# A change to a kernel

A Trainium2 kernel in Tile for eight cores. Each change is traced through the code before it is run; then its result is given, and at the end why.

## The inputs

From the reference program:

~~~python
kernel_name = 'mk_xattn_ffn_d1_seqx_r2_837a37'
~~~

The reference program's inputs, by name, type and shape, before any split over the cores:

~~~text
x: bfloat16 [4, 1024, 1024]
ctx_1024: bfloat16 [4, 1024, 512]
L0_xattn_in_proj_w: bfloat16 [1024, 512]
L0_xattn_conv_w: bfloat16 [1024, 4]
L0_xattn_conv_b: bfloat16 [1024]
L0_xattn_x_proj_w: bfloat16 [64, 1024]
L0_xattn_dt_proj_w: bfloat16 [1024, 32]
L0_xattn_dt_proj_b: bfloat16 [1024]
L0_xattn_A_log: bfloat16 [1024, 16]
L0_xattn_D: bfloat16 [1024]
L0_ffn_switch_w: bfloat16 [8, 1048576]
L0_ffn_switch_b: bfloat16 [8]
L0_ffn_w1: bfloat16 [8, 64, 64]
L0_ffn_b1: bfloat16 [8, 64]
L0_ffn_w2: bfloat16 [8, 64, 64]
L0_ffn_b2: bfloat16 [8, 64]
L0_ffn_w3: bfloat16 [1024, 1024]
L0_ffn_b3: bfloat16 [1024]
~~~

## The kernel

This version passes the check below. Lines that stand in the diff are not repeated here, as marked.

~~~python
# ... lines 1 to 4 stand in the diff
dt = mybir.dt
AF = mybir.ActivationFunctionType
ALU = mybir.AluOpType
AX = mybir.AxisListType
G = [list(range(8))]
M8 = ("core_a", "core_b", "hbm")
# ... lines 11 to 30 stand in the diff
    es = ExitStack()
# ... lines 32 to 102 stand in the diff
                nc.vector.bn_stats(st[:, i, :], v)
            mv = work.tile([128, 2], f32, name="mv" + tag)
            nc.vector.bn_aggr(mv[:], st[:].rearrange("p a b -> p (a b)"))
            r = work.tile([128, 3], f32, name="r" + tag)
            nc.vector.tensor_scalar(r[:, 0:1], mv[:, 1:2], 1e-5, None, ALU.add)
# ... lines 108 to 193 stand in the diff
        b3r = const.tile([1, 1024], bf, name="b3r")
        ones1 = const.tile([1, 128], bf, name="ones1")
# ... lines 196 to 203 stand in the diff
            nc.vector.memset(onesf[:], 1.0)
            nc.sync.dma_start(b3r[:], ins["L0_ffn_b3"].unsqueeze(0))
# ... lines 206 to 257 stand in the diff
                nc.tensor.matmul(lg[32 * g:32 * g + 32, 0:256], xn[:, i * 32:(i + 1) * 32], sw[:, :, i * 32:(i + 1) * 32],
                                 start=(i < 4), stop=(i >= 28), tile_position=(0, 32 * g))
            lm = work.tile([128, 8, 32], f32, name="lm")
# ... lines 261 to 273 stand in the diff
            nc.vector.tensor_reduce(lo[:], pl[:, 0:64].rearrange("p (r e) -> p e r", r=8), AX.X, ALU.add)
            nc.vector.tensor_tensor(lo[:], lo[:], swb[:], ALU.add)
            mx = work.tile([128, 8], f32, name="mx")
            nc.vector.max(mx[:], lo[:])
            ix = work.tile([128, 8], dt.uint32, name="ix")
            nc.vector.max_index(ix[:], mx[:], lo[:])
            ng = work.tile([128, 1], f32, name="ng")
            nc.vector.tensor_scalar(ng[:], mx[:, 0:1], -1.0, None, ALU.mult)
            pe = work.tile([128, 8], f32, name="pe")
            se = work.tile([128, 1], f32, name="se")
            nc.scalar.activation(pe[:], mx[:], AF.Exp, bias=ng[:], accum_out=se[:])
            nc.vector.reciprocal(se[:], se[:])
            gt = work.tile([128, 2], f32, name="gt")
            nc.vector.tensor_scalar(gt[:], pe[:, 0:2], se[:], None, ALU.mult)
            pidx = [nc.tensor.value_load(ix[0:1, k:k + 1], min_val=0, max_val=7) for k in range(2)]
            aidx = [nc.scalar.value_load(ix[0:1, k:k + 1], min_val=0, max_val=7) for k in range(2)]
            W2g = work.tile([128, 2, 128], bf, name="W2g")
            b2s = work.tile([128, 2], f32, name="b2s")
            for k in range(2):
# ... lines 293 to 312 stand in the diff
                nc.tensor.matmul(p[:], ones1[:], b3r[:, h * 512:(h + 1) * 512], start=False, stop=False)
# ... lines 314 to 332 stand in the diff
~~~

## The check

Each version is built for the chip and then run in the instruction-level simulator with its race detector on. The run must end, and the outputs must be finite and agree with the reference within bounds. A version can fail by a data race, a semaphore race, a deadlock, NaN or inf, wrong values, a read of memory that it has not written, or a refusal by the build. The simulator fills memory that was never written with NaN and refuses most reads of bytes that still belong to an earlier tile. Tile gives a tile its slot at its first write; tiles of one tag take their slots in the order in which the code first writes them, while other ready work may be reordered; a deadlock over slots is found when the kernel is built.

## Change 1, to the kernel above

~~~diff
--- before.py
+++ after.py
@@ -1,4 +1,3 @@
-import numpy as np
 from concourse import mybir
 import concourse.bass as bass
 from concourse.masks import make_identity
@@ -11,20 +10,13 @@
 def input_shard_spec():
     return {
         "x": (None, M8, None),
-        "L0_xattn_in_proj_w": (M8, None),
-        "L0_xattn_conv_w": (M8, None),
-        "L0_xattn_conv_b": (M8,),
-        "L0_xattn_x_proj_w": (None, M8),
-        "L0_xattn_dt_proj_w": (M8, None),
-        "L0_xattn_dt_proj_b": (M8,),
-        "L0_xattn_A_log": (M8, None),
-        "L0_xattn_D": (M8,),
+        "L0_xattn_A_log": (None, M8),
         "L0_ffn_switch_w": (None, M8),
     }
 def kernel(tc, ins, outs):
     nc = tc.nc
     bf, f32 = dt.bfloat16, dt.float32
-    NB, L, NS = 4, 1024, 16
+    NB = 4
     out = outs[0]
     ins = {k: v[tuple(slice(None) for _ in v.shape)] for k, v in ins.items()}
     from contextlib import ExitStack
@@ -32,71 +24,118 @@
     with es:
         P = lambda name, bufs, **k: es.enter_context(tc.tile_pool(name=name, bufs=bufs, **k))
         const = P("const", 1)
+        one = P("one", 1)
         work = P("work", 2)
-        scan = P("scan", 3)
-        one = P("one", 1)
-        bcp = P("bcp", 3)
-        psp = P("psp", 6, space=bass.MemoryType.PSUM)
-        psy = P("psy", 2, space=bass.MemoryType.PSUM)
+        ddp = P("ddp", 3)
+        gatp = P("gatp", 4)
+        yrp = P("yrp", 2)
+        dap = P("dap", 3)
+        prp = P("prp", 2)
+        gen = P("gen", 2, space=bass.MemoryType.PSUM)
+        dbp = P("dbp", 2, space=bass.MemoryType.PSUM)
+        ysp = P("ysp", 1, space=bass.MemoryType.PSUM)
         dram = P("dram", 1, space=bass.MemoryType.DRAM)
-        def ps(n=512, d=f32):
-            return psp.tile([128, n], d, name="ps", tag="ps")
-        cnt = [0]
-        def exchange(dst, src, **kw):
-            with tc.collective(replica_groups=G, shared_outs=[dst], sems=1) as cc:
-                (recv,) = cc.sems
-                inc = cc.remote_dma_broadcast_einops(dst, src, remote_sem=recv, **kw)
-                cc.wait_inc(recv, inc, acquire=[dst])
+        es.enter_context(tc.manual_schedule(engines={mybir.EngineType.Pool}))
+        def ps(d=f32):
+            return gen.tile([128, 512 if d == f32 else 1024], d, name="ps", tag="ps")
+        flip = [0]
+        def ps0(d=f32):
+            flip[0] += 1
+            if flip[0] % 2:
+                return ps(d)
+            t = dbp.tile([128, 1024], f32, name="db", tag="db")
+            if d == f32:
+                return t[:, 0:512]
+            return t[:].bitcast(bf)[:, 0:1024]
+        ev = [0]
+        def evac(o, i):
+            ev[0] += 1
+            if ev[0] % 2:
+                nc.scalar.copy(o, i)
+            else:
+                nc.vector.tensor_copy(o, i)
+        pid_s = nc.sync.partition_id()
+        pid_t = nc.tensor.partition_id()
+        bigA = one.tile([128, 8192], bf, name="bigA", tag="bigA")
+        ipT = bigA[:, 0:4096].rearrange("p (k e) -> p k e", k=4)
+        cdiag = bigA[:, 4096:8192].rearrange("p (e j c) -> p e j c", e=8, j=4)
+        ipn_t = yrp.tile([128, 4096], bf, name="yr", tag="yr")
+        ipn = ipn_t[:].rearrange("p (e d) -> p e d", e=8)
+        ipv = ins["L0_xattn_in_proj_w"].rearrange("(e p) d -> p e d", p=128)
+        def load_ctx(bs):
+            nb = len(bs)
+            t = one.tile([128, 8192], bf, name="bigB", tag="bigB")
+            cN = t[:, 0:1536].rearrange("p (b d) -> p b d", b=3)[:, 0:nb, :]
+            cH = t[:, 1536:3072].rearrange("p (b d) -> p b d", b=3)[:, 0:nb, :]
+            cT = t[:, 3072:3072 + 4 * nb * 131].rearrange("p (k b l) -> p k b l", k=4, b=nb)
+            xin = t[:, 4644:4644 + 8 * nb * 131].rearrange("p (e b l) -> p e b l", e=8, b=nb)
+            for i, b in enumerate(bs):
+                nc.sync.dma_start(cN[:, i, :], ins["ctx_1024"][b, bass.ds(pid_s * 128, 128), :])
+            for i, b in enumerate(bs):
+                nc.sync.dma_start(cH[0:3, i, :], ins["ctx_1024"][b, bass.ds((pid_s * 128 + 1021) % 1024, 3), :])
+            return cN, cH, cT, xin
+        for q in range(4):
+            nc.scalar.dma_start(ipn[:, 2 * q:2 * q + 2, :], ipv[:, 2 * q:2 * q + 2, :])
+        ctx0 = load_ctx([0])
         ident = const.tile([128, 128], bf, name="ident")
         make_identity(nc, ident[:])
-        ctxN0 = None
-        def load_ctx(b):
-            t = one.tile([128, 8, 512], bf, name="ctxN")
-            v = ins["ctx_1024"][b].rearrange("(t p) d -> p t d", p=128)
-            for q in range(4):
-                nc.sync.dma_start(t[:, 2 * q:2 * q + 2, :], v[:, 2 * q:2 * q + 2, :])
-            return t
-        ipw = const.tile([128, 512], bf, name="ipw")
-        nc.scalar.dma_start(ipw[:], ins["L0_xattn_in_proj_w"][:, :])
-        ctx0 = load_ctx(0)
-        small = const.tile([128, 4 + 32 + 16], bf, name="small")
-        nc.scalar.dma_start(small[:, 0:4], ins["L0_xattn_conv_w"][:, :])
-        nc.scalar.dma_start(small[:, 4:36], ins["L0_xattn_dt_proj_w"][:, :])
-        nc.scalar.dma_start(small[:, 36:52], ins["L0_xattn_A_log"][:, :])
-        vec = const.tile([128, 3], bf, name="vec")
-        nc.scalar.dma_start(vec[:, 0:1], ins["L0_xattn_conv_b"].unsqueeze(1))
-        nc.scalar.dma_start(vec[:, 1:2], ins["L0_xattn_dt_proj_b"].unsqueeze(1))
-        nc.scalar.dma_start(vec[:, 2:3], ins["L0_xattn_D"].unsqueeze(1))
-        xpw = const.tile([64, 128], bf, name="xpw")
-        nc.scalar.dma_start(xpw[:], ins["L0_xattn_x_proj_w"][:, :])
+        sml = const.tile([128, 8, 4 + 32 + 2 + 2], bf, name="sml")
+        nc.scalar.dma_start(sml[:, :, 0:4], ins["L0_xattn_conv_w"].rearrange("(e p) j -> p e j", p=128))
+        nc.scalar.dma_start(sml[:, :, 4:36], ins["L0_xattn_dt_proj_w"].rearrange("(e p) j -> p e j", p=128))
+        nc.scalar.dma_start(sml[:, :, 36:38], ins["L0_xattn_A_log"].rearrange("(e p) j -> p e j", p=128))
+        row8 = const.tile([16, 128], bf, name="row8")
+        nc.scalar.dma_start(row8[0:8, :], ins["L0_xattn_conv_b"].rearrange("(e p) -> e p", p=128))
+        nc.scalar.dma_start(row8[8:16, :], ins["L0_xattn_D"].rearrange("(e p) -> e p", p=128))
+        xpn_t = one.tile([128, 1024], bf, name="w3n", tag="w3n")
+        xpn = xpn_t[0:64, :]
+        nc.sync.dma_start(xpn, ins["L0_xattn_x_proj_w"][:, :])
+        dtT = const.tile([33, 1024], bf, name="dtT")
+        nc.sync.dma_start(dtT[32:33, :], ins["L0_xattn_dt_proj_b"].unsqueeze(0))
         xt = const.tile([128, 4, 1024], bf, name="xt")
         for b in range(NB):
             nc.scalar.dma_start(xt[:, b, :], ins["x"][b])
-        smf = const.tile([128, 4 + 3], f32, name="smf")
-        nc.vector.tensor_copy(smf[:, 0:4], small[:, 0:4])
-        nc.vector.tensor_copy(smf[:, 4:7], vec[:])
-        convb, dtb, Dv = smf[:, 4:5], smf[:, 5:6], smf[:, 6:7]
-        Aneg = const.tile([128, 16], f32, name="Aneg")
-        nc.scalar.activation(Aneg[:], small[:, 36:52], AF.Exp)
+        selt = const.tile([3, 8, 3], bf, name="selt")
+        nc.vector.memset(selt[:], 0.0)
+        nc.vector.tensor_copy(selt[:, 1:8, :], ident[0:3, 0:3].unsqueeze(1).broadcast_to([3, 7, 3]))
+        sel2 = const.tile([2, 2, 128], bf, name="sel2")
+        nc.vector.tensor_copy(sel2[:], ident[0:2, 0:2].unsqueeze(2).broadcast_to([2, 2, 128]))
+        smf = const.tile([128, 8, 6], f32, name="smf")
+        nc.vector.tensor_copy(smf[:, :, 0:4], sml[:, :, 0:4])
+        p = ps0(bf)
+        nc.tensor.transpose(p[:, 0:16], row8[:], ident[0:16, 0:16])
+        nc.vector.tensor_copy(smf[:, :, 4:6], p[:, 0:16].rearrange("p (j e) -> p e j", j=2))
+        Aneg = const.tile([128, 8, 2], f32, name="Aneg")
+        nc.scalar.activation(Aneg[:], sml[:, :, 36:38], AF.Exp)
         nc.vector.tensor_scalar(Aneg[:], Aneg[:], -1.0, None, ALU.mult)
-        cdiag = const.tile([128, 5, 128], bf, name="cdiag")
-        for j in range(4):
-            nc.vector.tensor_scalar(cdiag[:, j, :], ident[:], smf[:, j:j + 1], None, ALU.mult)
-        nc.vector.tensor_scalar(cdiag[:, 4, :], ident[:], Dv, None, ALU.mult)
-        p = ps(1024, bf)
-        ipT = const.tile([128, 4, 128], bf, name="ipT")
         for k in range(4):
-            nc.tensor.transpose(p[:, k * 128:(k + 1) * 128], ipw[:, k * 128:(k + 1) * 128], ident[:])
-        nc.vector.tensor_copy(ipT[:].rearrange("p a b -> p (a b)"), p[:, 0:512])
-        p = ps(1024, bf)
-        nc.tensor.transpose(p[:, 0:64], xpw[:], ident[0:64, 0:64])
-        nc.tensor.transpose(p[0:32, 128:256], small[:, 4:36], ident[:])
-        xpT = const.tile([128, 64], bf, name="xpT")
-        nc.vector.tensor_copy(xpT[:], p[:, 0:64])
-        dtT = const.tile([32, 128], bf, name="dtT")
-        nc.vector.tensor_copy(dtT[:], p[0:32, 128:256])
-        mhalf = const.tile([128, 4], f32, name="mhalf")
+            p = ps0(bf)
+            for e in range(8):
+                nc.tensor.transpose(p[:, e * 128:(e + 1) * 128], ipn[:, e, k * 128:(k + 1) * 128], ident[:])
+            evac(ipT[:, k, :], p[:, 0:1024])
+        for e in range(8):
+            for j in range(4):
+                if j < 3:
+                    nc.vector.tensor_scalar(cdiag[:, e, j, :], ident[:], smf[:, e, j:j + 1], None, ALU.mult)
+                else:
+                    nc.gpsimd.tensor_scalar(cdiag[:, e, j, :], ident[:], smf[:, e, j:j + 1], 1.0, ALU.mult, ALU.mult)
+        p = ps0(bf)
+        xpT = const.tile([128, 8, 64], bf, name="xpT")
+        for e in range(8):
+            nc.tensor.transpose(p[:, e * 64:(e + 1) * 64], xpn[:, e * 128:(e + 1) * 128], ident[0:64, 0:64])
+        evac(xpT[:].rearrange("p a b -> p (a b)"), p[:, 0:512])
+        p = ps0(bf)
+        for e in range(8):
+            nc.tensor.transpose(p[0:32, e * 128:(e + 1) * 128], sml[:, e, 4:36], ident[:])
+        evac(dtT[0:32, :], p[0:32, 0:1024])
+        diagD = const.tile([128, 8, 128], bf, name="diagD")
+        for e in range(8):
+            nc.gpsimd.tensor_scalar(diagD[:, e, :], ident[:], smf[:, e, 5:6], 1.0, ALU.mult, ALU.mult)
+        mhalf = const.tile([128, 1], f32, name="mhalf")
         nc.vector.memset(mhalf[:], -0.5)
+        u = const.tile([128, 8, 4, 128], bf, name="u")
+        dd = [None] * NB
+        gat = {}
+        diagB, Cb, BTf, crec = {}, {}, {}, {}
         def ln_stats(views, tag):
             st = work.tile([128, 2, 6], f32, name="st" + tag)
             for i, v in enumerate(views):
@@ -108,86 +147,141 @@
             nc.gpsimd.tensor_tensor(r[:, 1:2], r[:, 0:1], mhalf[:, 0:1], ALU.pow)
             nc.vector.scalar_tensor_tensor(r[:, 2:3], mv[:, 0:1], -1.0, r[:, 1:2], ALU.mult, ALU.mult)
             return r[:, 1:2], r[:, 2:3]
-        sz = const.tile([128, 4, 1024], bf, name="sz")
-        def make_sz(b):
-            rs, nm = ln_stats([xt[:, b, 0:512], xt[:, b, 512:1024]], "z")
-            nc.scalar.activation(sz[:, b, :], xt[:, b, :], AF.Silu, bias=nm, scale=rs)
-        bcd = [dram.tile([32, 1024], bf, name=f"bcd{b}") for b in range(NB)]
-        def prep(b, ctxN):
-            ctxT = one.tile([128, 4, 1024], bf, name="ctxT")
+        def prep(bs, bufs4, pp, chunk):
+            cN, cH, cT, xin = bufs4
+            nb = len(bs)
+            b0 = bs[0]
+            W = nb * 128
             for k in range(4):
-                p = ps(1024, bf)
-                for t in range(8):
-                    nc.tensor.transpose(p[:, t * 128:(t + 1) * 128], ctxN[:, t, k * 128:(k + 1) * 128], ident[:])
-                if k % 2 == 0:
-                    nc.scalar.copy(ctxT[:, k, :], p[:])
+                p = pp()
+                pv = p[:, 0:nb * 131].rearrange("p (b l) -> p b l", b=nb)
+                for i in range(nb):
+                    nc.tensor.matmul(pv[:, i, 3:131], cN[:, i, k * 128:(k + 1) * 128], ident[:], start=True, stop=True)
+                    nc.tensor.matmul(pv[:, i, 0:3], cH[0:3, i, k * 128:(k + 1) * 128],
+                                     selt[:].rearrange("p a b -> p (a b)")[:, bass.ds(pid_t * 3, 3)], start=True, stop=True)
+                evac(cT[:, k, :, :], pv)
+            yield
+            uv = u[:, :, b0:b0 + nb, :]
+            for e in range(8):
+                p = pp()
+                pv = p[:, 0:nb * 131]
+                for k in range(4):
+                    nc.tensor.matmul(pv, ipT[:, k, e * 128:(e + 1) * 128], cT[:, k, :, :].rearrange("p b l -> p (b l)"), start=(k == 0), stop=(k == 3))
+                evac(xin[:, e, :, :].rearrange("p b l -> p (b l)"), pv)
+                if e % chunk == chunk - 1:
+                    yield
+            for e in range(8):
+                p = pp()
+                pv = p[:, 0:W].rearrange("p (b l) -> p b l", b=nb)
+                for j in range(4):
+                    nc.tensor.matmul(pv, cdiag[:, e, j, :], xin[:, e, :, j:j + 128], start=(j == 0), stop=(j == 3))
+                nc.scalar.activation(uv[:, e, :, :], pv, AF.Silu, bias=smf[:, e, 4:5])
+                if e % chunk == chunk - 1 and e < 7:
+                    yield
+            p = pp()
+            for e in range(8):
+                nc.tensor.matmul(p[0:64, 0:W].rearrange("p (b l) -> p b l", b=nb), xpT[:, e, :], uv[:, e, :, :], start=(e == 0), stop=(e == 7))
+            xdt = one.tile([33, W], bf, name="xdt", tag="xdt%d" % nb)
+            xdc = one.tile([64, nb, 128], bf, name="xdc", tag="xdc%d" % nb)
+            nc.scalar.copy(xdt[0:32, :], p[0:32, 0:W])
+            nc.vector.memset(xdt[32:33, :], 1.0)
+            nc.vector.tensor_copy(xdc[32:64, :, :].rearrange("p b l -> p (b l)"), p[32:64, 0:W])
+            p = pp()
+            for i in range(nb):
+                for e in range(8):
+                    nc.tensor.matmul(p[:, i * 32:i * 32 + 16], uv[:, e, i, :], xpT[:, e, 32:48], start=(e == 0), stop=(e == 7))
+            BTs = one.tile([128, nb, 16], bf, name="BTs", tag="BTs%d" % nb)
+            nc.vector.tensor_copy(BTs[:], p[:, 0:nb * 32].rearrange("p (b n) -> p b n", n=32)[:, :, 0:16])
+            yield
+            BTr = one.tile([128, nb, 8, 2], bf, name="BTr", tag="BTr%d" % nb)
+            cr = one.tile([2, nb, 8, 128], bf, name="crec") if nb == 1 else dram.tile([2, nb, 8, 128], bf, name="crecd")
+            yield "want"
+            with tc.collective(replica_groups=G, shared_outs=[BTr[:], cr[:]], sems=2) as cc:
+                yield "in"
+                s0, s1 = cc.sems
+                i0 = cc.remote_dma_broadcast_einops(BTr[:], BTs[:], remote_sem=s0, rearrange="R p b (S j) -> S p b R j")
+                i1 = cc.remote_dma_broadcast_einops(cr[:], xdc[48:64, :, :], remote_sem=s1, rearrange="R (S j) b f -> S j b R f")
+                cc.wait_inc(s0, i0, acquire=[BTr[:]])
+                cc.wait_inc(s1, i1, acquire=[cr[:]])
+            BF = one.tile([128, nb, 8, 2], f32, name="BTf", tag="BTf%d" % nb)
+            for i, b in enumerate(bs):
+                dd[b] = ddp.tile([128, 8, 2, 128], bf, name="dd", tag="dd")
+                crec[b] = cr[:, i, :, :]
+                BTf[b] = BF[:, i, :, :]
+            eg = 4 if nb == 1 else 1
+            du = one.tile([128, 8, 3, 128], bf, name="du", tag="du")
+            for e0 in range(0, 8, eg):
+                p = pp()
+                for e in range(e0, e0 + eg):
+                    nc.tensor.matmul(p[:, (e - e0) * W:(e - e0 + 1) * W], dtT[:, e * 128:(e + 1) * 128], xdt[:, :], start=True, stop=True)
+                if nb == 1:
+                    nc.scalar.activation(dd[b0][:, e0:e0 + 4, 0, :], p[:, 0:512].rearrange("p (e l) -> p e l", e=4), AF.Softplus)
                 else:
-                    nc.scalar.copy(ctxT[:, k, :], p[:])
-            xin = work.tile([128, 1028], bf, name="xin")
-            nc.vector.memset(xin[:, 0:4], 0.0)
-            for h in range(2):
-                p = ps()
-                for k in range(4):
-                    nc.tensor.matmul(p[:], ipT[:, k, :], ctxT[:, k, h * 512:(h + 1) * 512], start=(k == 0), stop=(k == 3))
-                nc.scalar.copy(xin[:, 4 + h * 512:4 + (h + 1) * 512], p[:])
-            u = work.tile([128, 1024], bf, name="u")
-            xd_part = one.tile([64, 1024], bf, name="xdp")
-            for h in range(2):
-                p = ps()
-                for j in range(4):
-                    nc.tensor.matmul(p[:], cdiag[:, j, :], xin[:, 1 + j + h * 512:1 + j + h * 512 + 512], start=(j == 0), stop=(j == 3))
-                nc.scalar.activation(u[:, h * 512:(h + 1) * 512], p[:], AF.Silu, bias=convb)
-            for h in range(2):
-                p = ps()
-                nc.tensor.matmul(p[0:64, :], xpT[:], u[:, h * 512:(h + 1) * 512], start=True, stop=True)
-                nc.scalar.copy(xd_part[:, h * 512:(h + 1) * 512], p[0:64, :])
-            rec = one.tile([64, 8, 128], bf, name="xrec")
-            exchange(rec[:], xd_part[:].rearrange("p (s f) -> p s f", s=8), rearrange="R p S f -> S p R f")
-            p = ps()
+                    dl = work.tile([128, 3, 128], bf, name="dl")
+                    nc.scalar.activation(dl[:], p[:, 0:W].rearrange("p (b l) -> p b l", b=3), AF.Softplus)
+                    nc.vector.tensor_tensor(du[:, e0, :, :], dl[:], uv[:, e0, :, :], ALU.mult)
+                    for i, b in enumerate(bs):
+                        nc.gpsimd.tensor_copy(dd[b][:, e0, 0, :], dl[:, i, :])
+                    if e0 % chunk == chunk - 1:
+                        yield
+            for i, b in enumerate(bs):
+                for hh in range(2):
+                    sl = slice(4 * hh, 4 * hh + 4)
+                    if nb == 1:
+                        nc.vector.tensor_tensor(du[:, sl, 0, :], dd[b][:, sl, 0, :], uv[:, sl, 0, :], ALU.mult)
+                    p = ps(bf) if nb > 1 else ps0(bf)
+                    for e in range(4 * hh, 4 * hh + 4):
+                        nc.tensor.transpose(p[:, e * 128:(e + 1) * 128], du[:, e, i, :], ident[:])
+                    nc.scalar.copy(dd[b][:, sl, 1, :], p[:, hh * 512:hh * 512 + 512].rearrange("p (e l) -> p e l", e=4))
+                yield
+            nc.vector.tensor_copy(BF[:], BTr[:])
+        def bc_setup(b):
+            diagB[b] = work.tile([128, 2, 8, 128], bf, name="diagB")
             for r in range(8):
-                nc.tensor.matmul(p[0:64, 0:128], ident[0:64, 0:64], rec[:, r, :], start=(r == 0), stop=(r == 7))
-            xs = work.tile([64, 128], bf, name="xs")
-            nc.scalar.copy(xs[:], p[0:64, 0:128])
-            xd = work.tile([64, 8, 128], bf, name="xd")
-            exchange(xd[:], xs[:], repeat="R p f -> S p R f")
-            xdf = xd[:].rearrange("p s f -> p (s f)")
-            nc.sync.dma_start(bcd[b][:], xdf[32:64, :])
-            delta = work.tile([128, 1024], bf, name="delta")
-            for h in range(2):
-                p = ps()
-                nc.tensor.matmul(p[:], dtT[:], xdf[0:32, h * 512:(h + 1) * 512], start=True, stop=True)
-                nc.scalar.activation(delta[:, h * 512:(h + 1) * 512], p[:], AF.Softplus, bias=dtb)
-            du = work.tile([128, 1024], bf, name="du")
-            nc.vector.tensor_tensor(du[:], delta[:], u[:], ALU.mult)
-            return u, delta, du
-        def scan_stage(b, u, delta, du):
-            py = [psy.tile([128, 512], f32, name=f"py{h}", tag="py") for h in range(2)]
-            for h in range(2):
-                nc.tensor.matmul(py[h][:], cdiag[:, 4, :], u[:, h * 512:(h + 1) * 512], start=True, stop=False)
-            for n in range(NS):
-                if n % 2 == 0:
-                    Bb = bcp.tile([128, 2, 1024], bf, name="Bb")
-                    nc.sync.dma_start(Bb[:], bcd[b][n:n + 2, :].unsqueeze(0).broadcast_to([128, 2, 1024]))
-                    Cb = bcp.tile([128, 2, 1024], bf, name="Cb")
-                    nc.sync.dma_start(Cb[:], bcd[b][16 + n:16 + n + 2, :].unsqueeze(0).broadcast_to([128, 2, 1024]))
-                dA = scan.tile([128, 1024], f32, name="dA")
-                nc.scalar.activation(dA[:], delta[:], AF.Exp, scale=Aneg[:, n:n + 1])
-                db = scan.tile([128, 1024], bf, name="db")
-                nc.vector.tensor_tensor(db[:], du[:], Bb[:, n % 2, :], ALU.mult)
-                hh = scan.tile([128, 1024], bf, name="hh")
-                nc.vector.tensor_tensor_scan(hh[:], dA[:], db[:], 0.0, ALU.mult, ALU.add)
-                pr = scan.tile([128, 1024], bf, name="pr")
-                nc.gpsimd.tensor_tensor(pr[:], hh[:], Cb[:, n % 2, :], ALU.mult)
+                for n in range(2):
+                    nc.scalar.activation(diagB[b][:, n, r, :], ident[:], AF.Copy, scale=BTf[b][:, r, n:n + 1])
+            Cb[b] = work.tile([128, 2, 1024], bf, name="Cb")
+            if b > 0:
+                nc.sync.dma_start(Cb[b][:], crec[b].rearrange("j r f -> j (r f)").unsqueeze(0).broadcast_to([128, 2, 1024]))
+                return
+            for n in range(2):
                 for h in range(2):
-                    nc.tensor.matmul(py[h][:], ident[:], pr[:, h * 512:(h + 1) * 512], start=False, stop=(n == NS - 1))
-            yg = one.tile([128, 1024], bf, name="yg")
-            for h in range(2):
-                nc.vector.tensor_tensor(yg[:, h * 512:(h + 1) * 512], py[h][:], sz[:, b, h * 512:(h + 1) * 512], ALU.mult)
-            yr = work.tile([128, 8, 128], bf, name="yr")
-            exchange(yr[:], yg[:].rearrange("p (s f) -> p s f", s=8), rearrange="R p S f -> S p R f")
-            return yr
-        sw = const.tile([128, 8, 1024], bf, name="sw")
-        w3T = const.tile([128, 8, 1024], bf, name="w3T")
+                    p = ps()
+                    nc.tensor.matmul(p[:], sel2[:, n, :], crec[b].rearrange("p r f -> p (r f)")[:, h * 512:(h + 1) * 512], start=True, stop=True)
+                    nc.scalar.copy(Cb[b][:, n, h * 512:(h + 1) * 512], p[:])
+        def gather(b, gs):
+            for g in gs:
+                gat[b, g] = gatp.tile([128, 8, 2, 2, 128], bf, name="gat", tag="gat")
+            with tc.collective(replica_groups=G, shared_outs=[gat[b, g][:] for g in gs], sems=len(gs)) as cc:
+                yield
+                for s, g in zip(cc.sems, gs):
+                    dst = gat[b, g][:].rearrange("p r a t l -> p r (a t l)")
+                    inc = cc.remote_dma_broadcast_einops(dst, dd[b][:, 2 * g:2 * g + 2, :, :].rearrange("p a t l -> p (a t l)"),
+                                                         remote_sem=s, repeat="R p f -> S p R f")
+                    cc.wait_inc(s, inc, acquire=[gat[b, g][:]])
+        szT = const.tile([128, 4, 1024], bf, name="szT")
+        def make_sz():
+            szn = yrp.tile([128, 4096], bf, name="yr", tag="yr")
+            for b in range(NB):
+                rs, nm = ln_stats([xt[:, b, 0:512], xt[:, b, 512:1024]], "z")
+                nc.scalar.activation(szn[:, b * 1024:(b + 1) * 1024], xt[:, b, :], AF.Silu, bias=nm, scale=rs)
+            yield
+            szr = yrp.tile([128, 4096], bf, name="yr", tag="yr")
+            yield "want"
+            with tc.collective(replica_groups=G, shared_outs=[szr[:]], sems=1) as cc:
+                yield "in"
+                (s,) = cc.sems
+                inc = cc.remote_dma_broadcast_einops(szr[:].rearrange("p (b r f) -> p b r f", b=4, r=8),
+                                                     szn[:].rearrange("p (b s f) -> p b s f", b=4, s=8),
+                                                     remote_sem=s, rearrange="R p b S f -> S p b R f")
+                cc.wait_inc(s, inc, acquire=[szr[:]])
+            yield
+            for b in range(NB):
+                p = ps(bf)
+                for r in range(8):
+                    nc.tensor.transpose(p[:, r * 128:(r + 1) * 128], szr[:, b * 1024 + r * 128:b * 1024 + (r + 1) * 128], ident[:])
+                nc.scalar.copy(szT[:, b, :], p[:])
+                yield
         W1 = const.tile([128, 8 * 128], bf, name="W1")
         W2 = const.tile([128, 8 * 128], bf, name="W2")
         b12 = const.tile([128, 2, 8], f32, name="b12")
@@ -196,8 +290,14 @@
         onesf = const.tile([128, 128], f32, name="onesf")
         swb = const.tile([128, 8], f32, name="swb")
         mask = const.tile([128, 8, 32], bf, name="mask")
+        ffn = {}
         def setup_ffn():
+            sw_t = one.tile([128, 8192], bf, name="bigA", tag="bigA")
+            sw = sw_t[:].rearrange("p (e d) -> p e d", e=8)
             swv = ins["L0_ffn_switch_w"].rearrange("e (l d) -> l e d", d=1024)
+            w3_t = one.tile([128, 8192], bf, name="bigB", tag="bigB")
+            w3T = w3_t[:].rearrange("p (k f) -> p k f", k=8)
+            ffn["sw"], ffn["w3T"] = sw, w3T
             for e in range(8):
                 nc.sync.dma_start(sw[:, e, :], swv[:, e, :])
             nc.vector.memset(ones1[:], 1.0)
@@ -206,52 +306,70 @@
             swb16 = work.tile([128, 8], bf, name="swb16")
             nc.sync.dma_start(swb16[:], ins["L0_ffn_switch_b"].unsqueeze(0).broadcast_to([128, 8]))
             nc.vector.tensor_copy(swb[:], swb16[:])
-            for e in range(8):
-                for g in range(4):
-                    pass
-            nc.vector.tensor_copy(
-                mask[:],
-                ident[:].rearrange("p (g d) -> p g d", g=4)[:, 0:1, :].broadcast_to([128, 8, 32]))
+            idv = ident[:].rearrange("p (g d) -> p g d", g=4)
+            nc.vector.tensor_copy(mask[:], idv[:, 0:1, :].broadcast_to([128, 8, 32]))
             for g in range(1, 4):
-                nc.vector.tensor_tensor(
-                    mask[:], mask[:],
-                    ident[:].rearrange("p (g d) -> p g d", g=4)[:, g:g + 1, :].broadcast_to([128, 8, 32]), ALU.add)
+                nc.vector.tensor_tensor(mask[:], mask[:], idv[:, g:g + 1, :].broadcast_to([128, 8, 32]), ALU.add)
+            yield
             for wi, (wname, Wt, bname) in enumerate((("L0_ffn_w1", W1, "L0_ffn_b1"), ("L0_ffn_w2", W2, "L0_ffn_b2"))):
-                nat = one.tile([128, 8, 128], bf, name="wnat")
+                nat_t = one.tile([128, 1024], bf, name="w3n", tag="w3n")
+                nat = nat_t[:].rearrange("p (e f) -> p e f", e=8)
                 nc.vector.memset(nat[:], 0.0)
                 v = ins[wname].rearrange("e a b -> a e b")
                 nc.sync.dma_start(nat[0:64, :, 0:64], v)
                 nc.sync.dma_start(nat[64:128, :, 64:128], v)
-                p = ps(1024, bf)
+                p = ps(bf)
                 for e in range(8):
                     nc.tensor.transpose(p[:, e * 128:(e + 1) * 128], nat[:, e, :], ident[:])
                 nc.scalar.copy(Wt[:], p[:])
                 bn = one.tile([8, 128], bf, name="bnat")
                 nc.sync.dma_start(bn[:, 0:64], ins[bname][:, :])
                 nc.sync.dma_start(bn[:, 64:128], ins[bname][:, :])
-                p = ps(1024, bf)
+                p = ps(bf)
                 nc.tensor.transpose(p[:, 0:8], bn[:], ident[0:8, 0:8])
                 nc.vector.tensor_copy(b12[:, wi, :], p[:, 0:8])
+                yield
             for j in range(8):
-                w3n = work.tile([128, 1024], bf, name="w3n")
+                w3n = one.tile([128, 1024], bf, name="w3n", tag="w3n")
                 nc.sync.dma_start(w3n[:], ins["L0_ffn_w3"][j * 128:(j + 1) * 128, :])
-                p = ps(1024, bf)
+                p = ps(bf)
                 for k in range(8):
                     nc.tensor.transpose(p[:, k * 128:(k + 1) * 128], w3n[:, k * 128:(k + 1) * 128], ident[:])
                 nc.scalar.copy(w3T[:, :, j * 128:(j + 1) * 128], p[:].rearrange("p (k f) -> p k f", k=8))
-        def token_stage(b, yr):
+                yield
+        ysum, yrec = {}, {}
+        def y_start(b):
+            ysum[b] = ysp.tile([128, 1024], f32, name="ys")
+            for e in range(8):
+                nc.tensor.matmul(ysum[b][:, e * 128:(e + 1) * 128], u[:, e, b, :], diagD[:, e, :], start=(e % 4 == 0), stop=False)
+        def y_add(b, g):
+            yr = yrec[b, g]
+            for a in range(2):
+                e = 2 * g + a
+                for r in range(8):
+                    for n in range(2):
+                        nc.tensor.matmul(ysum[b][:, e * 128:(e + 1) * 128], yr[:, r, 2 * a + n, :], ident[:], start=False,
+                                         stop=(e % 4 == 3 and r == 7 and n == 1))
+        tk = {}
+        od = [dram.tile([8, 128, 1024], bf, name=f"od{b}") for b in range(NB)]
+        def token_a(b):
+            yg = one.tile([128, 1024], bf, name="tt", tag="tt")
+            for h in range(2):
+                sl = slice(h * 512, (h + 1) * 512)
+                nc.vector.tensor_tensor(yg[:, sl], ysum[b][:, sl], szT[:, b, sl], ALU.mult)
             px = [ps() for _ in range(2)]
             for h in range(2):
-                nc.tensor.matmul(px[h][:], ident[:], xt[:, b, h * 512:(h + 1) * 512], start=True, stop=False)
-                for r in range(4):
-                    nc.tensor.matmul(px[h][:, r * 128:(r + 1) * 128], yr[:, 4 * h + r, :], ident[:], start=False, stop=(r == 3))
+                sl = slice(h * 512, (h + 1) * 512)
+                nc.tensor.matmul(px[h][:], ident[:], xt[:, b, sl], start=True, stop=False)
+                nc.tensor.matmul(px[h][:], ident[:], yg[:, sl], start=False, stop=True)
             rs, nm = ln_stats([px[0][:], px[1][:]], "t")
-            xn = one.tile([128, 1024], bf, name="xn")
+            xn = one.tile([128, 1024], bf, name="xn", tag="xn")
             x1 = one.tile([128, 1024], bf, name="x1")
             for h in range(2):
                 nc.scalar.activation(xn[:, h * 512:(h + 1) * 512], px[h][:], AF.Identity, bias=nm, scale=rs)
             for h in range(2):
                 nc.scalar.copy(x1[:, h * 512:(h + 1) * 512], px[h][:])
+            sw = ffn["sw"]
             lg = ps()
             for i in range(32):
                 g = i % 4
@@ -261,13 +379,22 @@
             nc.vector.tensor_tensor(lm[:].rearrange("p a b -> p (a b)"), lg[:, 0:256], mask[:].rearrange("p a b -> p (a b)"), ALU.mult)
             lp = work.tile([128, 8], f32, name="lp")
             nc.vector.tensor_reduce(lp[:], lm[:], AX.X, ALU.add)
-            lr = work.tile([128, 8, 8], f32, name="lr")
-            exchange(lr[:], lp[:], repeat="R p f -> S p R f")
-            p = ps(1024, bf)
+            p = ps(bf)
             for k in range(8):
                 nc.tensor.transpose(p[:, k * 128:(k + 1) * 128], xn[:, k * 128:(k + 1) * 128], ident[:])
             xnT = one.tile([128, 1024], bf, name="xnT")
             nc.scalar.copy(xnT[:], p[:])
+            tk[b] = (x1, xnT, lp)
+        def token_b(b):
+            x1, xnT, lp = tk[b]
+            w3T = ffn["w3T"]
+            lr = work.tile([128, 8, 8], f32, name="lr")
+            with tc.collective(replica_groups=G, shared_outs=[lr[:]], sems=1) as cc:
+                yield
+                (s,) = cc.sems
+                inc = cc.remote_dma_broadcast_einops(lr[:], lp[:], remote_sem=s, repeat="R p f -> S p R f")
+                cc.wait_inc(s, inc, acquire=[lr[:]])
+            yield
             pl = ps()
             nc.tensor.matmul(pl[:, 0:64], onesf[:], lr[:].rearrange("p a b -> p (a b)"), start=True, stop=True)
             lo = work.tile([128, 8], f32, name="lo")
@@ -293,20 +420,22 @@
                 nc.scalar.activation(W2g[:, k, :], W2[:, bass.ds(aidx[k] * 128, 128)], AF.Copy, scale=gt[:, k:k + 1])
                 nc.scalar.activation(b2s[:, k:k + 1], b12[:, 1, bass.ds(aidx[k], 1)], AF.Copy, scale=gt[:, k:k + 1])
             nc.vector.tensor_tensor(b2s[:, 0:1], b2s[:, 0:1], b2s[:, 1:2], ALU.add)
-            hk = one.tile([128, 2, 1024], bf, name="hk")
+            hk_t = one.tile([128, 3072], bf, name="du", tag="du")
+            hk = hk_t[:, 0:2048].rearrange("p (k f) -> p k f", k=2)
             for k in range(2):
                 for h in range(2):
                     p = ps()
                     nc.tensor.matmul(p[:], W1[:, bass.ds(pidx[k] * 128, 128)], xnT[:, h * 512:(h + 1) * 512], start=True, stop=True)
                     nc.scalar.activation(hk[:, k, h * 512:(h + 1) * 512], p[:], AF.Gelu, bias=b12[:, 0, bass.ds(aidx[k], 1)])
-            tt = one.tile([128, 1024], bf, name="tt")
+            tt = one.tile([128, 1024], bf, name="tt", tag="tt")
             for h in range(2):
                 p = ps()
                 nc.tensor.matmul(p[:], ident[:], xnT[:, h * 512:(h + 1) * 512], start=True, stop=False)
                 for k in range(2):
                     nc.tensor.matmul(p[:], W2g[:, k, :], hk[:, k, h * 512:(h + 1) * 512], start=False, stop=(k == 1))
                 nc.scalar.activation(tt[:, h * 512:(h + 1) * 512], p[:], AF.Identity, bias=b2s[:, 0:1])
-            ob = one.tile([128, 1024], bf, name="ob")
+            yield
+            ob = one.tile([128, 1024], bf, name="xn", tag="xn")
             for h in range(2):
                 p = ps()
                 nc.tensor.matmul(p[:], ident[:], x1[:, h * 512:(h + 1) * 512], start=True, stop=False)
@@ -314,19 +443,120 @@
                 for k in range(8):
                     nc.tensor.matmul(p[:], tt[:, k * 128:(k + 1) * 128], w3T[:, k, h * 512:(h + 1) * 512], start=False, stop=(k == 7))
                 nc.scalar.copy(ob[:, h * 512:(h + 1) * 512], p[:])
-            og = one.tile([128, 8, 1024], bf, name="og")
-            exchange(og[:], ob[:], repeat="R p f -> S p R f")
-            ov = out[b].rearrange("(r p) f -> p r f", p=128)
+            with tc.collective(replica_groups=G, shared_outs=[od[b][:]], sems=1) as cc:
+                yield
+                (s,) = cc.sems
+                inc = cc.remote_dma_broadcast_einops(od[b][:], ob[:], remote_sem=s, repeat="R p f -> S R p f")
+                cc.wait_inc(s, inc, acquire=[od[b][:]])
+            ov = out[b].rearrange("(r p) f -> r p f", p=128)
             for q in range(4):
-                nc.sync.dma_start(ov[:, 2 * q:2 * q + 2, :], og[:, 2 * q:2 * q + 2, :])
-        st = prep(0, ctx0)
-        make_sz(0)
-        yr_prev = None
-        for b in range(NB):
-            yr = scan_stage(b, *st)
-            if b == 0:
-                setup_ffn()
-            if b + 1 < NB:
-                st = prep(b + 1, load_ctx(b + 1))
-                make_sz(b + 1)
-            token_stage(b, yr)
+                nc.sync.dma_start(ov[2 * q:2 * q + 2], od[b][2 * q:2 * q + 2])
+        def drain(g):
+            for _ in g:
+                pass
+        drain(prep([0], ctx0, ps0, 8))
+        drain(gather(0, [0, 1, 2, 3]))
+        bc_setup(0)
+        gsz = make_sz()
+        next(gsz)
+        ctx1 = load_ctx([1, 2, 3])
+        def background():
+            yield from gsz
+            yield from prep([1, 2, 3], ctx1, ps, 2)
+            yield from setup_ffn()
+        bgen = background()
+        bg_state = {"done": False, "hold": None}
+        def bg_next():
+            if bg_state["done"]:
+                return None
+            try:
+                return next(bgen)
+            except StopIteration:
+                bg_state["done"] = True
+                return None
+        gq = []
+        for b in range(1, NB):
+            for g in range(4):
+                gq.append((b, g))
+        tok = {}
+        pr = None
+        for T in range(NB * 16):
+            b, i = divmod(T, 16)
+            g, j = divmod(i, 4)
+            a, n = divmod(j, 2)
+            e = 2 * g + a
+            if i == 0:
+                if b > 0:
+                    bc_setup(b)
+            if i == 3:
+                if b > 0:
+                    y_add(b - 1, 3)
+                    token_a(b - 1)
+                y_start(b)
+            elif j == 3:
+                y_add(b, g - 1)
+            if i == 9 and b > 0:
+                tok[b - 1] = token_b(b - 1)
+            open_g = None
+            tag = None
+            if j == 0:
+                pr = prp.tile([128, 2, 2, 1024], bf, name="pr")
+            if j == 3:
+                yrec[b, g] = yrp.tile([128, 8, 4, 128], bf, name="yr", tag="yr")
+            dA = dap.tile([128, 8, 128], f32, name="dA")
+            nc.scalar.activation(dA[:], gat[b, g][:, :, a, 0, :], AF.Exp, scale=Aneg[:, e, n:n + 1])
+            db = dbp.tile([128, 1024], f32, name="db", tag="db")
+            for r in range(8):
+                nc.tensor.matmul(db[:, r * 128:(r + 1) * 128], gat[b, g][:, r, a, 1, :], diagB[b][:, n, r, :], start=True, stop=True)
+            h_ = dap.tile([128, 1024], bf, name="hh")
+            nc.vector.tensor_tensor_scan(h_[:], dA[:].rearrange("p r f -> p (r f)"), db[:], 0.0, ALU.mult, ALU.add)
+            def cmult():
+                nc.gpsimd.tensor_tensor(pr[:, a, n, :], h_[:], Cb[b][:, n, :], ALU.mult)
+            if j == 3:
+                yr = yrec[b, g]
+                with tc.collective(replica_groups=G, shared_outs=[yr[:]], sems=1) as cc:
+                    cmult()
+                    (s,) = cc.sems
+                    inc = cc.remote_dma_broadcast_einops(yr[:], pr[:].rearrange("p a n (s f) -> p (a n) s f", s=8),
+                                                         remote_sem=s, rearrange="R p a S f -> S p R a f")
+                    cc.wait_inc(s, inc, acquire=[yr[:]])
+            else:
+                opened = None
+                if j == 1 and b + 1 < NB and b > 0 and g > 0:
+                    opened = gather(b + 1, [g - 1])
+                elif j == 1 and b > 0 and g == 0:
+                    opened = gather(b, [3])
+                elif b == 0 and i == 13:
+                    opened = gather(1, [0, 1, 2])
+                elif b > 0 and i == 10:
+                    opened = tok[b - 1]
+                elif b > 1 and i == 2:
+                    opened = tok[b - 2]
+                elif b == 0 and bg_state["hold"] == "want":
+                    opened = bgen
+                if opened is None:
+                    cmult()
+                elif opened is bgen:
+                    bg_next()
+                    cmult()
+                    bg_state["hold"] = bg_next()
+                elif opened in tok.values():
+                    next(opened)
+                    cmult()
+                    next(opened, None)
+                else:
+                    next(opened)
+                    cmult()
+                    next(opened, None)
+            if b > 0 and i == 11:
+                next(tok[b - 1], None)
+            if bg_state["hold"] != "want" and (b == 0 or not bg_state["done"]) and j != 2:
+                for _ in range(2):
+                    if bg_state["hold"] != "want":
+                        bg_state["hold"] = bg_next()
+        y_add(3, 3)
+        token_a(3)
+        for q in (2, 3):
+            if q in tok:
+                drain(tok[q])
+        drain(token_b(3))
~~~

### Trace

1. Hunks in diff order.
 - Header: numpy is dropped, projection weights are no longer sharded, and `A_log` is sharded by state column.
 - Pools: new `one`, `ddp`, `gatp`, `yrp`, `dap`, `prp`; PSUM pools `gen` 2, `dbp` 2, `ysp` 1; Pool is scheduled manually.
 - Setup: `bigA`, `bigB`, `ipT`, `cdiag`, `xpT`, `dtT`, `diagD`, `selt`, `sel2`.
 - `prep` becomes a generator over a 128-row slice with two broadcasts.
 - `bc_setup`, `gather` and `make_sz` are new.
 - `setup_ffn` becomes a generator on shared tags.
 - `token_stage` splits into `token_a` and `token_b`, with `tt`, `xn`, `x1`, `xnT` in `one` (one slot each).
 - The driver loops `T` over 64 steps, then runs a tail.

2. PSUM space. `gen` holds 2 tiles of one bank, `dbp` 2 tiles of 4096 bytes (4 banks), and `ysp` one tile of 2 banks. The sum is 8 banks, which is all there are.

3. SBUF space, bytes per partition.
 - `const`: `xt`, `u`, `szT` 24576; `dtT`, `diagD`, `W1`, `W2`, `b3r` 10240; `xpT` 1024; the rest about 3390. About 39230.
 - `one`: `bigA`, `bigB` 32768; `w3n` 2048; `du` 6144; `tt`, `xn`, `x1`, `xnT` 8192; `crec` 2048; the `xdt`, `xdc` pairs 2048; the rest 768. The `BT*` tiles and `bnat` are in that rest. Sum 54272 at most.
 - `work`: about 11330 twice, 22660.
 - `ddp` 12288, `gatp` 32768, `yrp` 16384, `dap` 18432, `prp` 16384.
 Total about 212420, against about 208 KiB. It fits, by about half a KiB.

4. Do the accumulation flags hold in `ysum`? `start=(e % 4 == 0)` clears bank 0 at e=0 and bank 1 at e=4. At e=1 the bits of columns 128:256 are clear, so `start=False` overwrites. `y_add` then accumulates onto set bits. The Trainium skill's PSUM page describes this first idiom, one `first_mm` per bank with disjoint columns. In `prep`, the two `start=True` writes of columns 3:131 and 0:3 clear bits but not data, and neither is added to later. Closed.

5. Halo rows: core 0 loads rows 1021 to 1023, but `selt[:, 0, :]` is zero, so its halo is zero. Core 1 loads rows 125 to 127 with an identity block. The `bigB` views for three batches end at 4644 + 3144 = 7788 of 8192. In bounds.

6. Meaning of the shards. `BTr[p, b, R, j]` holds B at row p of chunk R for this core's two states. `diagB` scales identity rows by it; multiplied by the transposed du in `gat[..., 1, :]` it gives channel by time. `dA` uses delta from slot 0 and `Aneg[:, e, n]`. `szT` transposes `szr` chunk by chunk into local time by channel, matching `ysum`. The indices agree.

7. Background order at b=0.
 - T=0 leaves `hold` at "want"; T=1 opens the sz collective, then transposes b=0 and b=1.
 - T=3 transposes b=2, 3.
 - T=4 to T=9 run the projection and convolution, ending at "want".
 - T=10 opens the second `prep` collective and reaches the yield at e0=1.
 - T=12 finishes `dd[1]`, and T=13 opens `gather(1, [0, 1, 2])`, so its source is written.
 - T=15 copies `BF` before `bc_setup(1)` at T=16. `setup_ffn` sets `sw` at T=15, ahead of `token_a(0)` at T=19, and ends at T=21.
 No use precedes its writer here.

8. `gatp`, four slots: batch 0 takes all four. `gather(1, [0, 1, 2])` reuses groups 0 to 2, last read at T=11. `gather(b, [3])` at i=1 reuses the previous batch's group 3, and i=5, 9, 13 fetch the next batch's groups 0 to 2. Each predecessor's readers stand earlier in the code.

9. `yrp`, two slots: `ipn_t`, `szn`, `szr`, then the `yr` tiles. `yr(0, 0)` at T=3 follows `szn`, sent at T=1; `yr(0, 1)` at T=7 follows `szr`, last read at T=3. Later, `y_add(b, g-1)` runs before `yr(b, g)`. No cycle.

10. The one-slot token tags, in the steady state. For q=0, `token_a(0)` runs at b=1, i=3. `token_b(0)` advances twice at i=10 and once at i=11, stopping at the `yield` just before `ob`. At b=2, i=2 `opened = tok[b - 2]` runs `ob` and the output broadcast. Only then, at i=3, does `token_a(1)` write `tt`, `xn`, `x1`, `xnT` again. So `tt(0)` and `x1(0)` have had their last reads in the code before their slots are wanted. The same holds for q=1, finished at b=3, i=2.

11. The last trip. `tok[2]` is made at b=3, i=9, advanced at i=10 and i=11, and parked before `ob`. Step i=2 of a fifth batch does not exist, so nothing in the loop finishes it. The tail reads:
 `y_add(3,3)`
 `token_a(3)`
 `for q in (2, 3): if q in tok: drain(tok[q])`.
 So `token_a(3)` is written in the code before the rest of `token_b(2)`.

12. Can the scheduler reorder around that? `token_a(3)` first writes `yg`, tag "tt", one slot, held by `tt(2)`. That slot is released after the reads `nc.tensor.matmul(p[:], tt[:, k * 128:(k + 1) * 128], w3T...` in the drained part. Those reads do not depend on `yg`, so could they be issued first? Their `p = ps()` is a tile of tag "ps", two slots, and tiles of one tag are first written in code order. Ahead of it in that tag stand `px[0]`, `px[1]`, `lg` and the transpose tile of `token_a(3)`. `px[0]` and `px[1]` take both slots with the matmul on `xt`, and are freed only after the matmul on `yg`, the statistics and the `x1` copies. `lg` also needs `xn(3)`, which comes from `px`.

13. The ring is therefore: `yg(3)` waits for `tt(2)` to be released; that waits for the `ob` matmuls of q=2; those wait for a "ps" slot after `px(3)`; and `px(3)` waits for `yg(3)`. A second ring goes through `x1`: `x1(3)` needs the slot of `x1(2)`, which the same `ob` matmuls read, while `px(3)` stays held until `x1(3)` is copied. Neither ring depends on timing.

14. Weighing. The tight SBUF total closes, and the flags, shards and gather slots hold. The tail order is a slot cycle certain on every schedule, which the build should find before any run. The forecast is a deadlock over the slots of "tt" and "x1" against "ps".

Verdict before the run: it deadlocks (chance of passing: 6 in 100).

### Result

The version deadlocked.

~~~text
concourse.bass_interp.DeadlockException: Deadlock detected!
Tile tt_3250 (needed by I-3251, InstTensorTensor from kernel.py::359) is waiting for a slot of tag 'tt' (without tag= or offset=, a tile's tag is its name) of pool 'one' (bufs=1); all of that tag's slots are held by tt_3113.
If the tiles on a line above must be live at the same time, raise bufs= for their tag or give some of them another tag.
Core 0, ins I-3252, InstTensorTensor from kernel.py::359 deadlocked waiting for instruction I-3251, InstTensorTensor from kernel.py::359 to start in instruction I-3252
Core 0, ins I-3256, InstMatmult from kernel.py::364 deadlocked waiting for instruction I-3251, InstTensorTensor from kernel.py::359 to complete in instruction I-3256
Core 0, ins I-3258, InstMatmult from kernel.py::364 deadlocked waiting for instruction I-3252, InstTensorTensor from kernel.py::359 to complete in instruction I-3258
Core 0, ins I-3260, InstBNStats from kernel.py::142 deadlocked waiting for instruction I-3256, InstMatmult from kernel.py::364 to complete in instruction I-3260
Core 0, ins I-3261, InstBNStats from kernel.py::142 deadlocked waiting for instruction I-3258, InstMatmult from kernel.py::364 to complete in instruction I-3261
Core 0, ins I-3263, InstBNStatsAggregate from kernel.py::144 deadlocked waiting for instruction I-3260, InstBNStats from kernel.py::142 to complete in instruction I-3263
Core 0, ins I-3263, InstBNStatsAggregate from kernel.py::144 deadlocked waiting for instruction I-3261, InstBNStats from kernel.py::142 to complete in instruction I-3263
Core 0, ins I-3265, InstTensorScalarPtr from kernel.py::146 deadlocked waiting for instruction I-3263, InstBNStatsAggregate from kernel.py::144 to complete in instruction I-3265
Core 0, ins I-3266, InstTensorTensor from kernel.py::147 deadlocked waiting for instruction I-3265, InstTensorScalarPtr from kernel.py::146 to complete in instruction I-3266
Core 0, ins I-3267, InstTensorScalarPtr from kernels/tile_o
~~~

## Trying a fix

Steps 11 to 13 found it. `tt_3250` is the `yg` of `token_a(3)`, wanted by I-3251; `tt_3113` is the parked `tt` of `token_b(2)`. Draining `tok[2]` before `token_a(3)` releases `tt` and `x1` ahead of `px`, as step i=2 does for earlier batches.

~~~diff
--- before.py
+++ after.py
@@ -556,7 +556,7 @@
                         bg_state["hold"] = bg_next()
         y_add(3, 3)
-        token_a(3)
         for q in (2, 3):
             if q in tok:
                 drain(tok[q])
+        token_a(3)
         drain(token_b(3))
~~~

The `ob` matmuls now take their "ps" tiles before `px(3)`, so `tt(2)` and `x1(2)` are released without anything from `token_a(3)`, and `xn` keeps its order too. No tile or byte is added. The tail repeats the order already used at i=2 and i=3 of batches 2 and 3. The remaining risk is a race or wrong value in the rewritten collectives that the build's deadlock hid; steps 4 to 9 found none. Chance of passing: 87 in 100.

The patched version passed the check.

The pass confirms that the late drain was the fault and that no second fault stood behind it in the simulator; the patched version was not run on a chip. The patch cures the fault and gives up no part of the change. "The tail repeats the order already used at i=2 and i=3" is not exact: the loop finishes the old token stage before `y_add`, the tail after it. "`xn` keeps its order too" is not exact either: in the failed version `xn(3)` stood before `ob` of batch 2 in the tag "xn", and the patch puts `ob` first, as the loop does for earlier batches.

## Why change 1 failed

The rule is the stated Tile one: a slot is taken at the first write, and tiles of one tag are first written in code order, so the `ob` matmuls of batch 2, which need "ps" tiles written behind `px` of batch 3, cannot be moved ahead of `px`, while `px` keeps both slots until `yg` gets the slot that those matmuls must release. Before the change, `token_stage(b, yr)` was one function: every read of its `tt` and `x1` was written before the next call claimed those slots.

On a chip. The build stops while the instructions are being ordered, so no program exists and nothing reaches a chip.

The trace in hindsight. Steps 10 to 13 decided it, and step 11's order is the one that the patched version changes. Step 6 rested on tensor layouts that only the reference fixes. Step 3 gives `work` only as a sum, and its listed parts for `one` add to 54016, not 54272, so the total is about 212160 and the margin under about 212,800 roughly 650 bytes, not half a KiB; the patched version, which changes only the tail, shows that the space suffices. Its pass also settles the doubts of steps 4 to 9 for the simulator. Step 13's second ring, through `x1`, has no line in the printed message, but follows from the same one-slot pool, and the same repair removes it. Step 1 is wrong in two names: `one` and `make_sz` are not new, since the diff only moves the pool and rewrites the function as a generator. Neither this nor the sum in step 3 bears on the deadlock.

To carry over. When a stage is split into generators that share one-slot tags, follow the last iteration into the tail: look for readers of the old tile that are written after the next stage's claim on its slot. Such a reader must be able to run without the part of that stage that waits for the claim. It cannot when it needs a tile of a tag whose slots the stage takes first and holds until its own claim is met; writing the readers first avoids this.
